# A change to a kernel

A Trainium2 kernel in raw Bass. Each change is traced through the code before it is run; then its result is given, and at the end why.

## The inputs

From the reference program:

~~~python
kernel_name = 'mk_xattn_ffn_d2_seqx_r8_39a107'
~~~

The reference program's inputs, by name, type and shape:

~~~text
x: float32 [64, 64, 256]
ctx_1024: float32 [64, 64, 128]
fside_BxSx2_0: float32 [64, 64, 2]
L0_xattn_Wq: float32 [256, 256]
L0_xattn_Wkv: float32 [128, 512]
L0_xattn_Wout: float32 [256, 256]
L0_xattn_bout: float32 [256]
L0_ffn_w_r: float32 [256]
L0_ffn_b_r: float32 []
L0_ffn_w1: float32 [256, 1024]
L0_ffn_b1: float32 [1024]
L0_ffn_w2: float32 [1024, 256]
L0_ffn_b2: float32 [256]
L1_xattn_Wq: float32 [256, 256]
L1_xattn_bq: float32 [256]
L1_xattn_Wk: float32 [128, 256]
L1_xattn_bk: float32 [256]
L1_xattn_Wv: float32 [128, 256]
L1_xattn_bv: float32 [256]
L1_xattn_Wkv_dca: float32 [128, 512]
L1_xattn_bkv_dca: float32 [512]
L1_xattn_qn_w: float32 [16]
L1_xattn_qn_b: float32 [16]
L1_xattn_kn_w: float32 [16]
L1_xattn_kn_b: float32 [16]
L1_xattn_kn_dca_w: float32 [16]
L1_xattn_kn_dca_b: float32 [16]
L1_xattn_Wo: float32 [256, 256]
L1_xattn_bo: float32 [256]
L1_ffn_gate_w: float32 [64, 256]
L1_ffn_wg: float32 [64, 256, 96]
L1_ffn_wu: float32 [64, 256, 96]
L1_ffn_wd: float32 [64, 96, 256]
~~~

## The kernel

This version passes the check below. Parts that the changes do not touch are left out, as marked.

~~~python
from contextlib import ExitStack
import numpy as np
import concourse.bass as bass
import concourse.mybir as mybir
F32 = mybir.dt.float32
U32 = mybir.dt.uint32
ALU = mybir.AluOpType
ACT = mybir.ActivationFunctionType
AX = mybir.AxisListType
P = 128
B, S, D = 64, 64, 256
C = 128
T = B * S
NT = T // P
KC = D // P
# ... lines 16 to 19 left out
HG0 = H0 // G0
NHP0 = H0 // 2
VW0 = 2 * HD0 + 2
ROPE_BASE = 10000.0
TWO_PI = 2.0 * np.pi
ROUND = 12582912.0
F = 1024
FC = F // P
KEEP = S // 2
NQ = NT // 2
H1, HD1 = 16, 16
DCA = 16
MAIN = S - DCA
HR1 = H1 // KC // 2
NHP1 = H1 // 2
VW1 = 2 * 2 * HD1 + 4
HEAD_EPS = 1e-6
E, TOPK, I, CAP = 64, 8, 96, 64
# ... lines 38 to 43 stand in the diff
        step(n, n // 2, n % 2, [0 <= n - k < tiles for k in range(depth)])
    for n in range(first):
        peeled(n)
    with eng.Fori(first // 2, tiles // 2) as i:
        for u in range(2):
            step(2 * i + u, i, u, [True] * depth)
    for n in range(tiles, tiles + depth - 1):
        peeled(n)
def later(t, n):
    return not isinstance(t, int) or t >= n
def tile_of(buf, t):
    return buf[:, t, :] if isinstance(t, int) else buf[:, bass.ds(t, 1), :].rearrange("p a d -> p (a d)")
def column_of(buf, t):
    return buf[:, t:t + 1] if isinstance(t, int) else buf[:, bass.ds(t, 1)]
def spread(ap, n):
    return ap.rearrange("p (a k) -> p a k", a=1).to_broadcast([ap.shape[0], n, ap.shape[1]])
def stretch(ap, n):
    return ap.rearrange("p (h a) -> p h a", a=1).to_broadcast([ap.shape[0], ap.shape[1], n])
def row_statistics(dve, k, done):
    mean_e, mean_o = k.raw[:, :, 1], k.raw[:, :, 4]
    dve.tensor_tensor(k.mean2[:, :], mean_e, mean_o, ALU.add).then_inc(done, 1)
    dve.tensor_tensor(k.apart[:, :], mean_e, mean_o, ALU.subtract).then_inc(done, 1)
    dve.tensor_tensor(k.square[:, :], k.raw[:, :, 2], k.raw[:, :, 5], ALU.add).then_inc(done, 1)
    dve.wait_ge(done, 2)
    dve.scalar_tensor_tensor(out=k.spread2[:, :], in0=k.apart[:, :], scalar=0.25, in1=k.apart[:, :],
                             op0=ALU.mult, op1=ALU.mult).then_inc(done, 1)
    dve.wait_ge(done, 4)
    dve.scalar_tensor_tensor(out=k.var[:, :], in0=k.square[:, :], scalar=1.0 / D, in1=k.spread2[:, :],
                             op0=ALU.mult, op1=ALU.add).then_inc(done, 1)
def row_scales(act, k, statistics_done, ln_done, scale_done):
    act.wait_ge(statistics_done, 5)
    act.activation(k.lnv[:, :], k.var[:, :], ACT.Ln, bias=k.ln_eps[:, 0:1]).then_inc(ln_done, 1)
    act.wait_ge(ln_done, 1)
    act.activation(k.rstd[:, :], k.lnv[:, :], ACT.Exp, scale=-0.5).then_inc(scale_done, 1)
def row_shifts(dve, k, scale_done, shift_done):
    dve.wait_ge(scale_done, 1)
    dve.scalar_tensor_tensor(out=k.nmr[:, :], in0=k.mean2[:, :], scalar=-0.5, in1=k.rstd[:, :],
                             op0=ALU.mult, op1=ALU.mult).then_inc(shift_done, 1)
# ... lines 82 to 88 left out
    def sb(self, name, shape, dt=F32):
        return self.stack.enter_context(self.nc.sbuf_tensor(name, shape, dt))
# ... lines 91 to 96 left out
def first_attention(nc, ins, k, bank):
    with ExitStack() as stack:
# ... lines 99 to 112 left out
        xn_t = z.sb("xn_t", [P, 2, KC, P])
# ... lines 114 to 134 left out
        b_turn, b_q, b_k, b_v, b_s, b_pr, b_o = bank(0), bank(1), bank(2), bank(3), [bank(4), bank(5)], bank(6), bank(7)
# ... lines 136 to 149 left out
        def _(sp):
            for dst, src in consts:
                sp.dma_start(dst, src).then_inc(a_const, 16)
            def load(t, i, u):
                if later(t, 2):
                    sp.wait_ge(ctx_in[u], 16 * i)
                    sp.wait_ge(a_v, t - 1)
                    sp.wait_ge(a_k, t - 1)
                sp.dma_start(ctx_t[:, u, :], ins["ctx_t"][:, bass.ds(t * P, P)]).then_inc(ctx_in[u], 16)
            for c, part_in in enumerate(x_in):
                part = slice(c * NT // len(x_in), (c + 1) * NT // len(x_in))
                sp.dma_start(k.xres[:, part, :], x_rows[:, part, :]).then_inc(part_in, 16)
            load(0, 0, 0)
            load(1, 0, 1)
            for dst, src in weights:
                sp.dma_start(dst, src).then_inc(a_weights, 16)
# ... lines 166 to 169 left out
        def _(pool):
# ... lines 171 to 180 left out
            def step(n, i, u, on):
                if on[0]:
                    t = n
                    pool.wait_ge(a_xn, t + 1)
                    pool.tensor_tensor(tile_of(k.xres, t), tile_of(k.xres, t), bo[:, :], ALU.add).then_inc(a_bias, 1)
                    pool.wait_ge(a_krot, t + 1)
                    if later(t, 2):
                        pool.wait_ge(a_s, G0 * (t - 1))
                    for g in range(G0):
                        pool.tensor_tensor(k_bd[:, u, g, :, :], spread(k_rot[:, u, g, :], HG0),
                                           stretch(head_mask[:, :], S), ALU.mult).then_inc(a_kbd, 1)
            pipelined(pool, step, NT, 4)
        @block.tensor
        def _(pe):
# ... lines 195 to 237 left out
            def step(n, i, u, on):
# ... lines 239 to 243 left out
                if on[3]:
# ... lines 245 to 247 left out
                    pe.wait_ge(a_xnTc, n if on[0] else NT)
# ... lines 249 to 287 left out
                if on[0]:
# ... lines 289 to 291 left out
                    project(b_q, [lambda c, g: wq[:, c, g * 64:(g + 1) * 64], lambda c, g: wq_sw[:, c, g * 64:(g + 1) * 64]],
                            lambda c, b: xn_t[:, u, c, b * S:(b + 1) * S], KC).then_inc(a_q, 1)
# ... lines 294 to 299 left out
        def _(act):
            act.wait_ge(a_const, 16 * len(consts))
            for c in range(NANG):
                tiles = slice(c * BANK // S, (c + 1) * BANK // S)
                act.wait_ge(a_wrapped, c + 1)
                act.activation(sin_t[:, tiles, :].rearrange("p t s -> p (t s)"), ang[:, c % 2, :], ACT.Sin,
                               scale=sign[:, 0:1]).then_inc(a_sin, 1)
# ... lines 307 to 312 left out
            def step(n, i, u, on):
                t, tv, a, f = n, n - 1, n - 2, n - 3
                v = 1 - u
                def exps(g):
                    act.wait_ge(a_prT, G0 * a + g + 1)
                    if later(a, 1):
                        act.wait_ge(a_pv, G0 * (a - 1) + g + 1)
                    act.activation(pr_t[:, g, :, :].rearrange("p j q -> p (j q)"), b_pr[:, :], ACT.Exp).then_inc(a_exp, 1)
                if on[3]:
                    act.wait_ge(a_attT, f + 1)
                    act.activation(att_t[:, v, :, :].rearrange("p c q -> p (c q)"), b_turn[:, 0:D],
                                   ACT.Copy).then_inc(a_attTc, 1)
                if on[2]:
                    exps(0)
                if on[1]:
                    act.wait_ge(a_v, tv + 1)
                    if later(tv, 2):
                        act.wait_ge(a_pv, G0 * (tv - 1))
                    vp = b_v[:, :].rearrange("p (b n h d) -> p b n h d", b=2, n=NHP0, h=2)
                    for h in range(2):
                        act.activation(v_bd[64 * h:64 * h + 64, v, :, :, h * HD0:(h + 1) * HD0],
                                       vp[64 * h:64 * h + 64, :, :, h, :], ACT.Copy).then_inc(a_vbd, 1)
                if on[2]:
                    exps(1)
                if on[0]:
                    act.wait_ge(a_xnT, t + 1)
                    act.activation(xn_t[:, u, :, :].rearrange("p c q -> p (c q)"), b_turn[:, 0:D],
                                   ACT.Copy).then_inc(a_xnTc, 1)
                if on[2]:
                    exps(2)
                    exps(3)
# ... lines 344 to 440 left out
def kept_feed_forward(nc, ins, k, bank):
    with ExitStack() as stack:
# ... lines 443 to 532 left out
        def _(act):
# ... lines 534 to 536 left out
            def step(n, i, u, on):
                q, m = n, n - 1
                v = 1 - u
                if on[1]:
                    for c in range(FC):
                        act.wait_ge(f_h, FC * m + (c // 4) * 4 + 4)
                        if c == 0 and later(m, 2):
                            act.wait_ge(f_y, m - 1)
                        act.activation(hid[:, v, c, :], b_h[c // 4][:, (c % 4) * P:(c % 4 + 1) * P], ACT.Gelu_apprx_tanh,
                                       bias=k.b1[:, c:c + 1]).then_inc(f_gelu, 1)
                if on[0]:
                    act.wait_ge(f_xsT, q + 1)
                    if later(q, 2):
                        act.wait_ge(f_h, FC * (q - 1))
                    act.activation(xs_t[:, u, :, :].rearrange("p c s -> p (c s)"), b_xs[:, 0:KC * P],
                                   ACT.Copy).then_inc(f_xsTc, 1)
                    act.wait_ge(f_pickT, q + 1)
                    if later(q, 2):
                        act.wait_ge(f_returned, 2 * (q - 1))
                    act.activation(pick_t[:, u, :, :].rearrange("p j s -> p (j s)"), b_pick[:, 0:2 * P],
                                   ACT.Copy).then_inc(f_pickTc, 1)
            pipelined(act, step, NQ, 3)
        @block.vector
        def _(dve):
# ... lines 561 to 564 left out
            def step(n, i, u, on):
# ... lines 566 to 587 left out
                if on[0]:
                    for j in range(2):
                        t = 2 * q + j
                        row, own = b_row[:, j * P:(j + 1) * P], score[:, u, j:j + 1]
# ... lines 592 to 623 left out
def second_attention(nc, ins, k, bank):
    with ExitStack() as stack:
# ... lines 626 to 629 left out
        xn_t = z.sb("g_xn_t", [P, 2, KC, P])
# ... lines 631 to 659 left out
        b_turn, b_qk, b_v, b_pr = bank(0), bank(1), bank(2), bank(3)
# ... lines 661 to 685 left out
        def _(pool):
# ... lines 687 to 694 left out
            for h in range(2):
                rows = slice(64 * h, 64 * h + 64)
                for kind in range(2):
                    w = 4 * HD1 + 2 * kind + h
                    for u in range(2):
                        ones = v_bd[rows, u, :, :, w:w + 1].rearrange("p b n a -> p (b n) a")
                        pool.tensor_scalar(ones, ones, k.kind[rows, kind:kind + 1], None, ALU.add).then_inc(g_fill, 1)
                pool.wait_ge(g_fill, 4 + 4 * (h + 1))
            pool.wait_ge(g_obias, 1)
            def step(n, i, u, on):
                t, tk, w = n, n - 1, n - 3
                v = 1 - u
                if on[0]:
                    pool.wait_ge(g_xn_s, t + 1)
                    pool.tensor_tensor(tile_of(k.xres, t), tile_of(k.xres, t), out_bias[:, :], ALU.add).then_inc(g_bias, 1)
                if on[1]:
                    pool.wait_ge(g_kt, 2 * tk + 2)
                    if later(tk, 2):
                        pool.wait_ge(g_s, tk - 1)
                    pool.tensor_tensor(
                        k_bd[:, v, :, :, :, :].rearrange("p c b h s -> p (c b) h s"),
                        k_t[:, v, :, :].rearrange("p c (b a s) -> p (c b) a s", b=2, a=1).to_broadcast([P, 2 * KC, HR1, S]),
                        k.head_mask1[:, :].rearrange("p (a h e) -> p a h e", a=1, e=1).to_broadcast([P, 2 * KC, HR1, S]),
                        ALU.mult).then_inc(g_kbd, 1)
                if on[3]:
                    pool.wait_ge(g_div, w + 1)
                    if later(w, 2):
                        pool.wait_ge(g_attT, w - 1)
                    pool.tensor_tensor(att[:, v, :].rearrange("p (n w) -> p n w", n=NHP1),
                                       halves[:, v, :, 0:2, :].rearrange("p n w d -> p n (w d)"),
                                       halves[:, v, :, 2:4, :].rearrange("p n w d -> p n (w d)"), ALU.add).then_inc(g_att_s, 1)
# ... lines 726 to 834 left out
        def _(act):
# ... lines 836 to 839 left out
            def step(n, i, u, on):
                t, tk, a, w, f = n, n - 1, n - 2, n - 3, n - 4
                v = 1 - u
                def exps(e):
# ... lines 844 to 846 left out
                    act.activation(pr_t[:, e, :, :].rearrange("p j q -> p (j q)"), b_pr[:, :], ACT.Exp).then_inc(g_exp, 1)
# ... lines 848 to 854 left out
                if on[1]:
                    act.wait_ge(g_var_s, tk + 1)
                    act.activation(hlnv[:, v, :], var[:, v, :], ACT.Ln, scale=1.0 / HD1, bias=head_eps[:, 0:1]).then_inc(g_hln, 1)
# ... lines 858 to 860 left out
                    act.activation(hrstd[:, v, :], hlnv[:, v, :], ACT.Exp, scale=-0.5).then_inc(g_hrstd_s, 1)
                if on[0]:
# ... lines 863 to 865 left out
                    act.activation(xn_t[:, u, :, :].rearrange("p c q -> p (c q)"), b_turn[:, 0:D], ACT.Copy).then_inc(g_xnTc, 1)
                if on[3]:
                    exps(1)
                if on[4]:
# ... lines 870 to 872 left out
                    act.activation(att_t[:, u, :, :].rearrange("p c q -> p (c q)"), b_turn[:, 0:D], ACT.Copy).then_inc(g_attTc, 1)
                if on[1]:
# ... lines 875 to 878 left out
                    act.activation(q_t[:, v, :, :].rearrange("p c q -> p (c q)"), b_qk[:, 0:D], ACT.Identity,
                                   scale=k.norms[:, 0:1], bias=k.norms[:, 1:2]).then_inc(g_qt, 1)
                    for kind, cols, _ in kinds:
                        act.activation(k_t[:, v, :, :].rearrange("p c (b s) -> p (c b) s", b=2)[:, :, cols],
                                       b_qk[:, D:2 * D].rearrange("p (c s) -> p c s", s=S)[:, :, cols], ACT.Identity,
                                       scale=k.norms[:, 2 + 2 * kind:3 + 2 * kind],
                                       bias=k.norms[:, 3 + 2 * kind:4 + 2 * kind]).then_inc(g_kt, 1)
                if on[2]:
# ... lines 887 to 889 left out
                    for h in range(2):
                        rows = slice(64 * h, 64 * h + 64)
                        act.activation(v_bd[rows, u, :, :, 0:4 * HD1].rearrange("p b n (e f d) -> p f e (b n) d", e=2, f=2)[:, h],
                                       b_v[rows, :].rearrange("p (e m d) -> p e m d", e=2, d=HD1), ACT.Copy).then_inc(g_vc, 1)
            pipelined(act, step, NT, DEPTH)
        @block.vector
        def _(dve):
# ... lines 897 to 900 left out
            dve.tensor_tensor(out_bias[:, :], b_v[:, 0:D], k.bo1[:, :], ALU.add).then_inc(g_obias, 1)
            def step(n, i, u, on):
                t, tk, a, w, f = n, n - 1, n - 2, n - 3, n - 4
                v = 1 - u
                if on[0]:
                    if later(t, 2):
                        dve.wait_ge(g_xnT, t - 1)
                    dve.tensor_scalar(xn[:, u, :], tile_of(k.xres, t), column_of(k.rstd, t), column_of(k.nmr, t),
                                      ALU.mult, ALU.add).then_inc(g_xn_s, 1)
                if on[1]:
                    dve.wait_ge(g_sq_s, tk + 1)
                    dve.tensor_reduce(var[:, v, :], sq[:, v, :].rearrange("p (h d) -> p h d", d=HD1), AX.X, ALU.add).then_inc(g_var_s, 1)
                if on[2]:
# ... lines 914 to 916 left out
                    for kind, cols, _ in kinds:
                        dve.tensor_reduce(top[:, kind, :], sc[:, :, cols], AX.X, ALU.max).then_inc(g_top_s, 1)
                if on[1]:
# ... lines 920 to 922 left out
                    dve.tensor_tensor(hat[:, v, :].rearrange("p (h d) -> p h d", d=HD1), qk[:, v, :].rearrange("p (h d) -> p h d", d=HD1),
                                      stretch(hrstd[:, v, :], HD1), ALU.mult).then_inc(g_hat_s, 1)
                if on[2]:
                    if later(a, 2):
                        dve.wait_ge(g_prT, 2 * a - 2)
                    for kind, cols, count in kinds:
                        dve.wait_ge(g_top_s, 2 * a + kind + 1)
                        dve.tensor_tensor(su[:, :, cols], sc[:, :, cols], stretch(top[:, kind, :], count), ALU.subtract).then_inc(g_sub_s, 1)
                if on[4]:
                    dve.wait_ge(g_out, f + 1)
                    dve.wait_ge(g_bias, f + 1)
                    dve.tensor_tensor(tile_of(k.xres, f), b_turn[:, D:2 * D], tile_of(k.xres, f), ALU.add).then_inc(g_x3, 1)
                if on[3]:
                    o3 = b_o[:, :].rearrange("p (n w) -> p n w", w=P)
                    dve.wait_ge(g_pv, w + 1)
                    dve.reciprocal(rcp[:, :, :], o3[:, :, 4 * HD1:VW1]).then_inc(g_rcp_s, 1)
                if on[4]:
                    dve.wait_ge(g_x3, f + 1)
                    dve.bn_stats(tile_of(k.raw, f), tile_of(k.xres, f)).then_inc(g_raw_s, 1)
                if on[3]:
                    dve.wait_ge(g_rcp_s, w + 1)
                    if later(w, 2):
                        dve.wait_ge(g_att_s, w - 1)
                    dve.tensor_tensor(halves[:, v, :, :, :],
                                      o3[:, :, 0:4 * HD1].rearrange("p n (w d) -> p n w d", d=HD1),
                                      rcp[:, :, :].rearrange("p n (w a) -> p n w a", a=1).to_broadcast([P, NHP1, 4, HD1]),
                                      ALU.mult).then_inc(g_div, 1)
                if on[0]:
                    dve.wait_ge(g_qkp, t + 1)
                    if later(t, 2):
                        dve.wait_ge(g_hat_s, t - 1)
                    dve.tensor_tensor(qk[:, u, :], b_qk[:, :], k.wcen[:, 4 * D:6 * D], ALU.add).then_inc(g_qk_s, 1)
            pipelined(dve, step, NT, DEPTH)
            dve.wait_ge(g_raw_s, NT)
        inner.close()
        z.end()
# ... lines 959 to 1085 stand in the diff
    with ExitStack() as stack:
        z = Scope(nc, stack)
        best = z.sb("s_best", [P, CAP])
        best_t = z.sb("s_best_t", [CAP, P])
        both = z.sb("s_both", [E, P])
        first = z.sb("s_first", [E, 2, CAP])
        value = z.sb("s_value", [P, NP_E])
        empty, name = z.sb("s_empty", [P, NP_E]), z.sb("s_name", [P, NP_E])
        (s_max, s_rep, s_turn, s_turnc, s_back, s_backc, s_max2, s_rep2, s_dup, s_last, s_value_s, s_empty_s,
         s_name_s, s_token, s_move
         ) = z.sems(
             "s_max s_rep s_turn s_turnc s_back s_backc s_max2 s_rep2 s_dup s_last s_value_s s_empty_s s_name_s "
             "s_token s_move")
        rounds = CAP // 8
        inner = stack.enter_context(ExitStack())
        block = inner.enter_context(nc.Block())
        def first_of(dve, found, best, max_done, rep_done):
            for r in range(rounds):
                if r:
                    dve.wait_ge(rep_done, r)
                dve.max(best[:, 8 * r:8 * r + 8], found).then_inc(max_done, 1)
                if r < rounds - 1:
                    dve.wait_ge(max_done, r + 1)
                    dve.match_replace(found, best[:, 8 * r:8 * r + 8], found, 0.0).then_inc(rep_done, 1)
        @block.vector
        def _(dve):
            first_of(dve, k.found[:, :], best, s_max, s_rep)
            dve.wait_ge(s_backc, 1)
            first_of(dve, both[:, :], first[:, 0, :], s_max2, s_rep2)
            dve.wait_ge(s_max2, rounds)
            dve.tensor_copy(first[:, 1, :], first[:, 0, :]).then_inc(s_dup, 1)
            dve.wait_ge(s_last, 1)
            for h in range(2):
                rows = slice(64 * h, 64 * h + 64)
                dve.tensor_copy(value[rows, :], bank(2)[rows, 0:E].rearrange("p (j e) -> p j e", e=2)[:, :, h]).then_inc(s_value_s, 1)
            dve.wait_ge(s_value_s, 2)
            dve.tensor_scalar(empty[:, :], value[:, :], 0.0, k.row_number[:, 0:1], ALU.is_equal, ALU.mult).then_inc(s_empty_s, 1)
            dve.tensor_scalar(name[:, :], value[:, :], -1.0, float(T), ALU.mult, ALU.add).then_inc(s_name_s, 1)
            dve.wait_ge(s_empty_s, 1)
            dve.wait_ge(s_name_s, 1)
            dve.tensor_tensor(k.token[:, :], empty[:, :], name[:, :], ALU.add).then_inc(s_token, 1)
            dve.wait_ge(s_token, 1)
            dve.tensor_scalar(k.move[:, :], k.token[:, :], -1.0, k.spare_row[:, 0:1], ALU.mult, ALU.add).then_inc(s_move, 1)
            dve.wait_ge(s_move, 1)
        @block.tensor
        def _(pe):
            pe.wait_ge(s_max, rounds)
            pe.transpose(bank(0)[0:CAP, 0:P], best[:, :], k.ident[:, :]).then_inc(s_turn, 1)
            pe.wait_ge(s_turnc, 1)
            for h in range(2):
                m = pe.transpose(bank(1)[0:E, h * CAP:(h + 1) * CAP], best_t[:, h * E:(h + 1) * E], k.ident[0:CAP, 0:CAP])
            m.then_inc(s_back, 1)
            pe.wait_ge(s_dup, 1)
            pe.transpose(bank(2)[:, 0:E], first[:, :, :].rearrange("e a c -> e (a c)"), k.ident[0:E, 0:E]).then_inc(s_last, 1)
        @block.scalar
        def _(act):
            act.wait_ge(s_turn, 1)
            act.activation(best_t[:, :], bank(0)[0:CAP, 0:P], ACT.Copy).then_inc(s_turnc, 1)
            act.wait_ge(s_back, 1)
            act.activation(both[:, :], bank(1)[0:E, 0:P], ACT.Copy).then_inc(s_backc, 1)
        inner.close()
        z.end()
def experts(nc, ins, k, bank, out, table):
    with ExitStack() as stack:
# ... lines 1150 to 1163 left out
        add = z.sb("e_add", [P, 2, D])
# ... lines 1165 to 1172 left out
        b_row, b_turn, b_gu, b_y, b_sum = bank(0), bank(1), [bank(2), bank(3)], bank(4), bank(5)
# ... lines 1174 to 1176 left out
        def _(sp):
            def load(j, i, u):
                if later(j, 2):
                    sp.wait_ge(w_in[u], 48 * i)
                    sp.wait_ge(e_y, j - 1)
# ... lines 1182 to 1185 left out
                sp.dma_start(w_d[:, u, :, :], ins["L1_ffn_wd"].rearrange("e i d -> i e d")[:, bass.ds(2 * j, 2), :]).then_inc(w_in[u], 16)
# ... lines 1187 to 1192 left out
        def _(pool):
            pool.memset(pace[:, :], 0.0).then_inc(e_pace_fill, 1)
            pool.wait_ge(e_pace_fill, 1)
            def step(n, i, u, on):
                if on[0]:
                    if later(n, 1):
                        pool.wait_ge(e_pace_get, n)
                    if later(n, 2):
                        pool.wait_ge(e_gotT, n - 1)
                        pool.wait_ge(e_wcol_s, 2 * (n - 1))
                    pool.wait_ge(e_idx_s, n + 1)
                    pool.tensor_tensor(pace[:, 0:1], pace[:, 2:3], pace[:, 2:3], ALU.add).then_inc(e_pace_get, 1)
                    pool.indirect_dma_start(out=got[:, u, :], out_offset=None, in_=table[:, :],
                                            in_offset=bass.IndirectOffsetOnAxis(ap=idx[:, u:u + 1], axis=0)).then_inc(got_in[u], 16)
                if on[2]:
                    j = n - 2
                    if later(j, 1):
                        pool.wait_ge(e_pace_add, j)
                        pool.wait_ge(e_added, 16 * j)
                    pool.wait_ge(e_add_s, j + 1)
                    pool.tensor_tensor(pace[:, 1:2], pace[:, 2:3], pace[:, 2:3], ALU.add).then_inc(e_pace_add, 1)
                    pool.indirect_dma_start(out=out[:, :], out_offset=bass.IndirectOffsetOnAxis(ap=to[:, u:u + 1], axis=0),
                                            in_=add[:, u, :], in_offset=None, compute_op=ALU.add).then_inc(e_added, 16)
# ... lines 1216 to 1218 left out
        def _(pe):
            def step(n, i, u, on):
                v = 1 - u
                if on[2]:
                    j = n - 2
                    pe.wait_ge(e_part_s, j + 1)
                    if later(j, 1):
                        pe.wait_ge(e_add_s, j)
                    pe.matmul(b_sum[:, 0:D], twin[:, u, :], part[:, u, :], start=True, stop=True).then_inc(e_sum, 1)
                if on[0]:
                    pe.wait_ge(e_tok_s, n + 1)
                    if later(n, 1):
                        pe.wait_ge(e_twin_s, n)
                    pe.transpose(b_row[:, 0:P], tok[:, u:u + 1].to_broadcast([P, P]), k.ident[:, :]).then_inc(e_row, 1)
                if on[1]:
                    j = n - 1
                    pe.wait_ge(got_in[v], 16 * (i + u))
                    if later(j, 1):
                        pe.wait_ge(e_gotTc, j)
                    for c in range(KC):
                        m = pe.transpose(b_turn[:, c * P:(c + 1) * P], got[:, v, c * P:(c + 1) * P], k.ident[:, :])
                    m.then_inc(e_gotT, 1)
                    pe.wait_ge(e_gotTc, j + 1)
                    pe.wait_ge(w_in[v], 48 * (i + u))
                    if later(j, 2):
                        pe.wait_ge(e_hid_s, j - 1)
                    for w, o in ((w_g, 0), (w_u, P)):
                        for e in range(2):
                            for c in range(KC):
                                m = pe.matmul(b_gu[v][0:I, o + e * CAP:o + (e + 1) * CAP], w[:, v, e, c, :],
                                              got_t[:, v, c, e * CAP:(e + 1) * CAP], start=(c == 0), stop=(c == KC - 1))
                    m.then_inc(e_gu, 1)
                    pe.wait_ge(e_hid_s, j + 1)
                    if later(j, 1):
                        pe.wait_ge(e_part_s, j)
                    for e in range(2):
                        m = pe.matmul(b_y[e * CAP:(e + 1) * CAP, 0:D], hid[:, v, e * CAP:(e + 1) * CAP], w_d[:, v, e, :],
                                      start=True, stop=True)
                    m.then_inc(e_y, 1)
            pipelined(pe, step, NP_E, 3)
        @block.scalar
        def _(act):
            act.preload_act_table(ACT.Silu)
            def step(n, i, u, on):
                v = 1 - u
                if on[2]:
                    j = n - 2
                    act.wait_ge(e_sum, j + 1)
                    if later(j, 2):
                        act.wait_ge(e_added, 16 * (j - 1))
                    act.activation(add[:, u, :], b_sum[:, 0:D], ACT.Copy).then_inc(e_add_s, 1)
                if on[1]:
                    j = n - 1
                    act.wait_ge(e_gotT, j + 1)
                    if later(j, 2):
                        act.wait_ge(e_gu, j - 1)
                    act.activation(got_t[:, v, :, :].rearrange("p c q -> p (c q)"), b_turn[:, 0:D], ACT.Copy).then_inc(e_gotTc, 1)
                    act.wait_ge(e_gu, j + 1)
                    if later(j, 2):
                        act.wait_ge(e_hid_s, j - 1)
                    act.activation(act_g[:, v, :], b_gu[v][0:I, 0:P], ACT.Silu).then_inc(e_silu, 1)
            pipelined(act, step, NP_E, 3)
        @block.vector
        def _(dve):
            def step(n, i, u, on):
                v = 1 - u
                if on[0]:
# ... lines 1286 to 1289 left out
                    dve.tensor_copy(tok[:, u:u + 1], column_of(k.token, n)).then_inc(e_tok_s, 1)
                    dve.tensor_copy(idx[:, u:u + 1], column_of(k.token, n)).then_inc(e_idx_s, 1)
                if on[1]:
# ... lines 1293 to 1296 left out
                    for h in range(2):
                        rows = slice(64 * h, 64 * h + 64)
                        dve.tensor_copy(wcol[rows, v:v + 1], got[rows, v, bass.ds(D + 2 * j + h, 1)]).then_inc(e_wcol_s, 1)
# ... lines 1300 to 1302 left out
                    dve.tensor_tensor(hid[:, v, :], act_g[:, v, :], b_gu[v][0:I, P:2 * P], ALU.mult).then_inc(e_hid_s, 1)
                if on[0]:
# ... lines 1305 to 1308 left out
                    dve.tensor_scalar(twin[:, u, :], b_row[:, 0:P], tok[:, u:u + 1], None, ALU.is_equal, ALU.add,
                                      accum_out=count[:, u:u + 1]).then_inc(e_twin_s, 1)
                    dve.wait_ge(e_twin_s, n + 1)
                    dve.tensor_scalar(again[:, u:u + 1], count[:, u:u + 1], -1.0, k.second[:, 0:1], ALU.add, ALU.mult).then_inc(e_again_s, 1)
# ... lines 1313 to 1315 left out
                    dve.scalar_tensor_tensor(out=to[:, u:u + 1], in0=column_of(k.move, n), scalar=again[:, u:u + 1], in1=tok[:, u:u + 1],
                                             op0=ALU.mult, op1=ALU.add).then_inc(e_to_s, 1)
                if on[1]:
# ... lines 1319 to 1322 left out
                    dve.tensor_scalar(part[:, v, :], b_y[:, 0:D], wcol[:, v:v + 1], None, ALU.mult).then_inc(e_part_s, 1)
# ... lines 1324 to 1328 left out
def program(nc, ins, out, table):
    with ExitStack() as stack:
        z = Scope(nc, stack)
        psum = stack.enter_context(nc.psum_tensor("bank", [P, 8 * BANK], F32))
        def bank(first, count=1):
            return psum[:, first * BANK:(first + count) * BANK]
        k = Shared()
        k.xres = z.sb("xres", [P, NT, D])
# ... lines 1337 to 1339 left out
        k.rstd, k.nmr = z.sb("rstd", [P, NT]), z.sb("nmr", [P, NT])
        k.ident = z.sb("ident", [P, P])
# ... lines 1342 to 1346 left out
        k.same, k.earlier, k.slot = z.sb("same", [P, P]), z.sb("earlier", [P, P]), z.sb("slot", [P, 2 * KEEP])
# ... lines 1348 to 1357 left out
        k.later_loads += [
# ... lines 1359 to 1361 left out
            (k.wcen[b * S + first:b * S + first + count, keys], over_rows(bias, count))
            for b in range(2) for first, count, bias in ((0, MAIN, ins["main_k_b"]), (MAIN, DCA, ins["L1_xattn_bkv_dca"][0:D]))] + [
# ... lines 1364 to 1368 left out
        k.gate = z.sb("gate", [P, KC, E])
        k.countdown = z.sb("countdown", [P, NT])
        k.row_number, k.spare_row, k.second = z.sb("row_number", [P, 1]), z.sb("spare_row", [P, 1]), z.sb("second", [P, 1])
        k.token, k.move = z.sb("token", [P, NP_E]), z.sb("move", [P, NP_E])
        k.later_loads += [
            (k.gate[:, :, :], ins["gate_t"].rearrange("(c p) e -> p c e", p=P)), (k.countdown[:, :], ins["countdown"]),
            (k.row_number[:, :], ins["row_number"]), (k.spare_row[:, :], ins["spare_row"]), (k.second[:, :], ins["second"])]
        first_attention(nc, ins, k, bank)
        kept_feed_forward(nc, ins, k, bank)
        second_attention(nc, ins, k, bank)
        with nc.sbuf_tensor("found", [P, T // 2], F32) as found:
            k.found = found
            route(nc, ins, k, bank, out, table)
            fill_slots(nc, ins, k, bank)
        experts(nc, ins, k, bank, out, table)
def shape_constants():
    p = np.arange(P)
    d = p % HD0
    freq = (ROPE_BASE ** (-np.arange(2, dtype=np.float32) / 2)).astype(np.float32)
    freq4 = np.zeros((4, P), np.float32)
    freq4[2 * (p // 64) + d // 4, p] = freq[(d % 4) // 2]
    same = (p[:, None] // S == p // S).astype(np.float32)
    kept = np.arange(2 * KEEP)
    return {
        "ident": np.eye(P, dtype=np.float32),
        "freq4": freq4,
        "rope_sign": np.where(d % 2 == 0, -1.0, 1.0).astype(np.float32)[:, None],
# ... lines 1396 to 1402 stand in the diff
        "same_batch": same,
        "earlier": same * (p[None, :] < p[:, None]).astype(np.float32),
        "slot": np.where(p[:, None] // S == kept // KEEP, kept % KEEP, -1).astype(np.float32),
    }
def swap_pairs(w):
    return np.ascontiguousarray(w.reshape(w.shape[0], -1, 2)[:, :, ::-1].reshape(w.shape))
def by_parity(w):
    return np.ascontiguousarray(w.reshape(w.shape[0], NHP1, 2, HD1).transpose(0, 2, 1, 3).reshape(w.shape[0], D))
def lay_out(a):
    laid = {n: v for n, v in a.items() if n not in ("ctx_1024", "fside_BxSx2_0", "L0_ffn_b_r", "L0_ffn_b1")}
    laid["ctx_t"] = np.ascontiguousarray(a["ctx_1024"].reshape(T, C).T)
    laid["pos4"] = np.ascontiguousarray(a["fside_BxSx2_0"].reshape(NT, 2, S, 2).transpose(1, 3, 0, 2).reshape(4, NT * S))
    laid["wq_swapped"] = swap_pairs(a["L0_xattn_Wq"])
    laid["wk_swapped"] = swap_pairs(a["L0_xattn_Wkv"][:, 0:D])
    laid["ffn_b1_columns"] = np.ascontiguousarray(a["L0_ffn_b1"].reshape(FC, P).T)
    laid["ffn_b_r"] = a["L0_ffn_b_r"].reshape(1)
    for part, left, right in (("w", "L1_xattn_Wk", "L1_xattn_Wv"), ("b", "L1_xattn_bk", "L1_xattn_bv")):
        both = np.concatenate([np.asarray(laid.pop(left)), np.asarray(laid.pop(right))], axis=-1)
        heads = both.reshape(both.shape[:-1] + (H1, 2, HD1))
        for n, name in enumerate(("main_k_", "main_v_")):
            laid[name + part] = np.ascontiguousarray(heads[..., n, :]).reshape(both.shape[:-1] + (D,))
    laid["main_v_w"] = by_parity(laid["main_v_w"])
    laid["dca_v_w"] = by_parity(laid["L1_xattn_Wkv_dca"][:, D:2 * D])
    laid["value_bias_columns"] = np.ascontiguousarray(
        np.concatenate([laid.pop("main_v_b").reshape(KC, P), laid["L1_xattn_bkv_dca"][D:2 * D].reshape(KC, P)]).T)
    laid["gate_t"] = np.ascontiguousarray(laid.pop("L1_ffn_gate_w").T)
    laid["head_norms"] = np.ascontiguousarray(np.stack(
        [np.tile(a[f"L1_xattn_{n}"], P // HD1) for n in ("qn_w", "qn_b", "kn_w", "kn_b", "kn_dca_w", "kn_dca_b")], axis=1))
    laid.update(shape_constants())
    return laid
def kernel(**inputs):
# ... lines 1434 to 1436 left out
    laid = lay_out({n: np.asarray(v) for n, v in inputs.items()})
    arrays = {f"in_{n}": np.ascontiguousarray(v) for n, v in laid.items()}
    ins = {n: nc.dram_tensor(f"in_{n}", v.shape, mybir.dt.from_np(v.dtype), kind="ExternalInput").ap()
           for n, v in laid.items()}
    out = nc.dram_tensor("out", [T + P, D], F32, kind="ExternalOutput").ap()
    table = nc.dram_tensor("table", [T + P, ROW], F32, kind="Internal").ap()
    program(nc, ins, out, table)
    r = run_bass_kernel_spmd(nc, [arrays], core_ids=[0])
    return r.results[0]["out"][0:T].reshape(B, S, D)
~~~

## The check

Each version is built for the chip and then run in the instruction-level simulator with its race detector on. The run must end, and the outputs must be finite and agree with the reference within bounds. A version can fail by a data race, a semaphore race, a deadlock, NaN or inf, wrong values, a read of memory that it has not written, or a refusal by the build. The simulator fills memory that was never written with NaN and refuses most reads of bytes that still belong to an earlier tile.

## Change 1, to the kernel above

~~~diff
--- before.py
+++ after.py
@@ -38,6 +38,8 @@
 NP_E = E // 2
 ROW = D + E
 TAKEN = -3.0e38
+GT = 4
+ROWS_R = 4
 def pipelined(eng, step, tiles, depth):
     first = depth + depth % 2
     def peeled(n):
@@ -959,127 +961,167 @@
 def route(nc, ins, k, bank, out, table):
     with ExitStack() as stack:
         z = Scope(nc, stack)
-        row = z.sb("r_row", [P, 2, ROW])
-        xn_t = z.sb("r_xn_t", [P, 2, KC, P])
-        best = z.sb("r_best", [P, 2, TOPK])
-        neg = z.sb("r_neg", [P, 2])
-        marked = z.sb("r_marked", [P, 2, E])
-        ex = z.sb("r_ex", [P, 2, E])
-        chosen = z.sb("r_chosen", [P, 2, E])
-        total, share = z.sb("r_total", [P, 2]), z.sb("r_share", [P, 2])
-        vals = z.sb("r_vals", [P, 2 * E])
+        row = z.sb("r_row", [P, ROWS_R, GT, ROW])
+        xn_t = z.sb("r_xn_t", [P, 2, GT, KC, P])
+        best = z.sb("r_best", [P, 2, GT, TOPK])
+        neg = z.sb("r_neg", [P, 2, GT])
+        marked = z.sb("r_marked", [P, 2, GT, E])
+        ex = z.sb("r_ex", [P, 2, GT, E])
+        chosen = z.sb("r_chosen", [P, 2, GT, E])
+        total, share = z.sb("r_total", [P, 2, GT]), z.sb("r_share", [P, 2, GT])
+        vals = z.sb("r_vals", [P, 2, GT, E])
         zero = z.sb("r_zero", [P, ROW])
         (r_fill, r_stats, r_rowln, r_rowrstd, r_rownmr, r_xn, r_xnT, r_xnTc, r_log, r_best_s, r_neg_s,
-         r_marked_s, r_ex_s, r_chosen_s, r_share_s, r_w, r_vals_s, r_valsT, r_found, r_row0, r_row1, r_x3,
-         r_pad
+         r_marked_s, r_ex_s, r_vals_s, r_chosen_s, r_total_s, r_share_s, r_w, r_valsT, r_found,
+         r_row0, r_row1, r_row2, r_row3, r_x3, r_pad
          ) = z.sems(
              "r_fill r_stats r_rowln r_rowrstd r_rownmr r_xn r_xnT r_xnTc r_log r_best_s r_neg_s r_marked_s r_ex_s "
-             "r_chosen_s r_share_s r_w r_vals_s r_valsT r_found r_row0 r_row1 r_x3 r_pad")
-        row_out = [r_row0, r_row1]
-        b_turn, b_log, b_vals = bank(0), [bank(1), bank(2)], bank(3)
-        def tile_at(i, u, stage):
-            if stage == 1:
-                return i if u else i - 1 + NT // 2
-            return i - stage // 2 + u * (NT // 2)
+             "r_vals_s r_chosen_s r_total_s r_share_s r_w r_valsT r_found r_row0 r_row1 r_row2 r_row3 r_x3 r_pad")
+        row_out = [r_row0, r_row1, r_row2, r_row3]
+        b_turn, b_log, b_vals = [bank(0), bank(1)], [bank(2), bank(3)], [bank(4), bank(5)]
+        groups = NT // GT
+        def tile_in(g, j):
+            return 2 * g + j // 2 + (j % 2) * (NT // 2)
+        def rows_of(dram, g, h):
+            first = (2 * g + h * (NT // 2)) * P
+            return dram[first:first + 2 * P, :].rearrange("(t p) d -> p t d", p=P)
         inner = stack.enter_context(ExitStack())
         block = inner.enter_context(nc.Block())
         @block.sync
         def _(sp):
-            sp.dma_start(out[0:T, :].rearrange("(t p) d -> p t d", p=P), k.xres[:, :, :]).then_inc(r_x3, 16)
             sp.wait_ge(r_fill, 1)
             sp.dma_start(out[T:T + P, :], zero[:, 0:D]).then_inc(r_pad, 16)
             sp.dma_start(table[T:T + P, :], zero[:, :]).then_inc(r_pad, 16)
-            def step(n, i, u, on):
-                if on[1]:
-                    m, v, t = n - 1, 1 - u, tile_at(i, u, 1)
-                    sp.wait_ge(r_w, m + 1)
-                    sp.dma_start(table[bass.ds(t * P, P), :], row[:, v, :]).then_inc(row_out[v], 16)
-            pipelined(sp, step, NT, 2)
-            for v in range(2):
-                sp.wait_ge(row_out[v], 16 * (NT // 2))
+            for g in range(groups):
+                for h in range(2):
+                    first = 2 * g + h * (NT // 2)
+                    sp.dma_start(rows_of(out, g, h), k.xres[:, first:first + 2, :]).then_inc(r_x3, 16)
+                sp.wait_ge(r_xn, GT * (g + 1))
+                sp.wait_ge(r_w, g + 1)
+                for h in range(2):
+                    sp.dma_start(rows_of(table, g, h), row[:, g % ROWS_R, h::2, :]).then_inc(row_out[g % ROWS_R], 16)
+            for v in range(ROWS_R):
+                sp.wait_ge(row_out[v], 32 * (groups // ROWS_R))
             sp.wait_ge(r_pad, 32)
-            sp.wait_ge(r_x3, 16)
+            sp.wait_ge(r_x3, 32 * groups)
         @block.gpsimd
         def _(pool):
             pool.memset(zero[:, :], 0.0).then_inc(r_fill, 1)
+            for g in range(groups):
+                v = g % 2
+                pool.wait_ge(r_share_s, g + 1)
+                pool.wait_ge(r_chosen_s, g + 1)
+                if g >= ROWS_R:
+                    pool.wait_ge(row_out[g % ROWS_R], 32 * (g // ROWS_R))
+                pool.tensor_tensor(row[:, g % ROWS_R, :, D:ROW], chosen[:, v, :, :], stretch(share[:, v, :], E),
+                                   ALU.mult).then_inc(r_w, 1)
         @block.tensor
         def _(pe):
-            def step(n, i, u, on):
-                if on[2] and u == 1:
-                    pe.wait_ge(r_vals_s, n - 1)
-                    if later(n - 2, 2):
-                        pe.wait_ge(r_found, i - 1)
-                    pe.transpose(b_vals[:, 0:P], vals[:, :], k.ident[:, :]).then_inc(r_valsT, 1)
-                if on[0]:
-                    pe.wait_ge(r_xn, n + 1)
-                    if later(n, 1):
-                        pe.wait_ge(r_xnTc, n)
-                    for c in range(KC):
-                        m = pe.transpose(b_turn[:, c * P:(c + 1) * P], row[:, u, c * P:(c + 1) * P], k.ident[:, :])
-                    m.then_inc(r_xnT, 1)
-                    pe.wait_ge(r_xnTc, n + 1)
-                    if later(n, 2):
-                        pe.wait_ge(r_marked_s, n - 1)
-                        pe.wait_ge(r_ex_s, n - 1)
-                    for c in range(KC):
-                        m = pe.matmul(b_log[u][:, 0:E], xn_t[:, u, c, :], k.gate[:, c, :], start=(c == 0), stop=(c == KC - 1))
+            for n in range(groups + 3):
+                g = n
+                if g < groups:
+                    for j in range(GT):
+                        pe.wait_ge(r_xn, GT * g + j + 1)
+                        if j % 2 == 0 and g:
+                            pe.wait_ge(r_xnTc, 2 * (g - 1) + j // 2 + 1)
+                        for c in range(KC):
+                            m = pe.transpose(b_turn[j // 2][:, ((j % 2) * KC + c) * P:((j % 2) * KC + c + 1) * P],
+                                             row[:, g % ROWS_R, j, c * P:(c + 1) * P], k.ident[:, :])
+                        if j % 2:
+                            m.then_inc(r_xnT, 1)
+                g = n - 1
+                if 0 <= g < groups:
+                    v = g % 2
+                    pe.wait_ge(r_xnTc, 2 * g + 2)
+                    if g >= 2:
+                        pe.wait_ge(r_marked_s, GT * (g - 1))
+                        pe.wait_ge(r_ex_s, GT * (g - 1))
+                    for j in range(GT):
+                        for c in range(KC):
+                            m = pe.matmul(b_log[v][:, j * E:(j + 1) * E], xn_t[:, v, j, c, :], k.gate[:, c, :],
+                                          start=(c == 0), stop=(c == KC - 1))
                     m.then_inc(r_log, 1)
-            pipelined(pe, step, NT, 3)
+                g = n - 3
+                if 0 <= g < groups:
+                    v = g % 2
+                    pe.wait_ge(r_vals_s, g + 1)
+                    if g >= 2:
+                        pe.wait_ge(r_found, g - 1)
+                    for p in range(GT // 2):
+                        m = pe.transpose(b_vals[v][:, p * P:(p + 1) * P],
+                                         vals[:, v, 2 * p:2 * p + 2, :].rearrange("p j e -> p (j e)"), k.ident[:, :])
+                    m.then_inc(r_valsT, 1)
         @block.scalar
         def _(act):
             row_scales(act, k, r_stats, r_rowln, r_rowrstd)
-            def step(n, i, u, on):
-                if on[1]:
-                    m, v = n - 1, 1 - u
-                    act.wait_ge(r_neg_s, m + 1)
-                    act.wait_ge(r_marked_s, m + 1)
-                    if later(m, 2):
-                        act.wait_ge(r_chosen_s, m - 1)
-                    act.activation(ex[:, v, :], b_log[v][:, 0:E], ACT.Exp, bias=neg[:, v:v + 1]).then_inc(r_ex_s, 1)
-                if on[2] and u == 1:
-                    act.wait_ge(r_valsT, i)
-                    act.activation(k.found[:, bass.ds((i - 1) * P, P)], b_vals[:, 0:P], ACT.Copy).then_inc(r_found, 1)
-                if on[0]:
-                    act.wait_ge(r_xnT, n + 1)
-                    if later(n, 2):
-                        act.wait_ge(r_log, n - 1)
-                    act.activation(xn_t[:, u, :, :].rearrange("p c q -> p (c q)"), b_turn[:, 0:D], ACT.Copy).then_inc(r_xnTc, 1)
-            pipelined(act, step, NT, 3)
+            def normalise(g):
+                act.wait_ge(r_rownmr, 1)
+                if g >= ROWS_R:
+                    act.wait_ge(row_out[g % ROWS_R], 32 * (g // ROWS_R))
+                for j in range(GT):
+                    t = tile_in(g, j)
+                    act.activation(row[:, g % ROWS_R, j, 0:D], tile_of(k.xres, t), ACT.Identity, bias=column_of(k.nmr, t),
+                                   scale=column_of(k.rstd, t)).then_inc(r_xn, 1)
+            normalise(0)
+            for n in range(groups + 3):
+                g = n
+                if g < groups:
+                    for h in range(2):
+                        act.wait_ge(r_xnT, 2 * g + h + 1)
+                        act.activation(xn_t[:, g % 2, 2 * h:2 * h + 2, :, :].rearrange("p j c q -> p (j c q)"),
+                                       b_turn[h][:, :], ACT.Copy).then_inc(r_xnTc, 1)
+                if n + 1 < groups:
+                    normalise(n + 1)
+                g = n - 1
+                if 0 <= g < groups:
+                    v = g % 2
+                    act.wait_ge(r_neg_s, g + 1)
+                    act.wait_ge(r_log, g + 1)
+                    act.wait_ge(r_marked_s, GT * (g + 1))
+                    if g >= 2:
+                        act.wait_ge(r_chosen_s, g - 1)
+                    for j in range(GT):
+                        act.activation(ex[:, v, j, :], b_log[v][:, j * E:(j + 1) * E], ACT.Exp,
+                                       bias=neg[:, v, j:j + 1]).then_inc(r_ex_s, 1)
+                g = n - 3
+                if 0 <= g < groups:
+                    act.wait_ge(r_valsT, g + 1)
+                    act.activation(k.found[:, g * 2 * P:(g + 1) * 2 * P], b_vals[g % 2][:, 0:2 * P], ACT.Copy).then_inc(r_found, 1)
         @block.vector
         def _(dve):
             row_statistics(dve, k, r_stats)
             row_shifts(dve, k, r_rowrstd, r_rownmr)
-            def step(n, i, u, on):
-                if on[1]:
-                    dve.wait_ge(r_log, n)
-                if on[0]:
-                    t = tile_at(i, u, 0)
-                    if later(n, 2):
-                        dve.wait_ge(row_out[u], 16 * i)
-                        dve.wait_ge(r_xnT, n - 1)
-                    dve.tensor_scalar(row[:, u, 0:D], tile_of(k.xres, t), column_of(k.rstd, t), column_of(k.nmr, t),
-                                      ALU.mult, ALU.add).then_inc(r_xn, 1)
-                if on[1]:
-                    m, v, t = n - 1, 1 - u, tile_at(i, u, 1)
-                    dve.max(best[:, v, :], b_log[v][:, 0:E]).then_inc(r_best_s, 1)
-                    dve.wait_ge(r_best_s, m + 1)
-                    if later(m, 2):
-                        dve.wait_ge(r_ex_s, m - 1)
-                    dve.tensor_scalar(neg[:, v:v + 1], best[:, v, 0:1], -1.0, None, ALU.mult).then_inc(r_neg_s, 1)
-                    dve.match_replace(marked[:, v, :], best[:, v, :], b_log[v][:, 0:E], TAKEN).then_inc(r_marked_s, 1)
-                    dve.wait_ge(r_marked_s, m + 1)
-                    if v == 0 and later(m, 2):
-                        dve.wait_ge(r_valsT, i)
-                    dve.tensor_scalar(vals[:, E * v:E * v + E], marked[:, v, :], TAKEN, column_of(k.countdown, t),
-                                      ALU.is_equal, ALU.mult).then_inc(r_vals_s, 1)
-                    dve.wait_ge(r_ex_s, m + 1)
-                    dve.scalar_tensor_tensor(out=chosen[:, v, :], in0=marked[:, v, :], scalar=TAKEN, in1=ex[:, v, :],
-                                             op0=ALU.is_equal, op1=ALU.mult, accum_out=total[:, v:v + 1]).then_inc(r_chosen_s, 1)
-                    dve.wait_ge(r_chosen_s, m + 1)
-                    dve.reciprocal(share[:, v:v + 1], total[:, v:v + 1]).then_inc(r_share_s, 1)
-                    dve.wait_ge(r_share_s, m + 1)
-                    dve.tensor_scalar(row[:, v, D:ROW], chosen[:, v, :], share[:, v:v + 1], None, ALU.mult).then_inc(r_w, 1)
-            pipelined(dve, step, NT, 3)
+            for n in range(1, groups + 2):
+                g = n - 1
+                if g < groups:
+                    v = g % 2
+                    dve.wait_ge(r_log, g + 1)
+                    for j in range(GT):
+                        dve.max(best[:, v, j, :], b_log[v][:, j * E:(j + 1) * E]).then_inc(r_best_s, 1)
+                    dve.wait_ge(r_best_s, GT * (g + 1))
+                    if g >= 2:
+                        dve.wait_ge(r_ex_s, GT * (g - 1))
+                    dve.tensor_scalar(neg[:, v, :], best[:, v, :, 0], -1.0, None, ALU.mult).then_inc(r_neg_s, 1)
+                    for j in range(GT):
+                        dve.match_replace(marked[:, v, j, :], best[:, v, j, :], b_log[v][:, j * E:(j + 1) * E],
+                                          TAKEN).then_inc(r_marked_s, 1)
+                g = n - 2
+                if g >= 0:
+                    v = g % 2
+                    dve.wait_ge(r_marked_s, GT * (g + 1))
+                    if g >= 2:
+                        dve.wait_ge(r_valsT, g - 1)
+                        dve.wait_ge(r_w, g - 1)
+                    dve.scalar_tensor_tensor(out=vals[:, v, :, :], in0=marked[:, v, :, :], scalar=TAKEN,
+                                             in1=stretch(k.countdown[:, GT * g:GT * g + GT], E),
+                                             op0=ALU.is_equal, op1=ALU.mult).then_inc(r_vals_s, 1)
+                    dve.wait_ge(r_ex_s, GT * (g + 1))
+                    dve.scalar_tensor_tensor(out=chosen[:, v, :, :], in0=marked[:, v, :, :], scalar=TAKEN,
+                                             in1=ex[:, v, :, :], op0=ALU.is_equal, op1=ALU.mult).then_inc(r_chosen_s, 1)
+                    dve.wait_ge(r_chosen_s, g + 1)
+                    dve.tensor_reduce(total[:, v, :], chosen[:, v, :, :], AX.X, ALU.add).then_inc(r_total_s, 1)
+                    dve.wait_ge(r_total_s, g + 1)
+                    dve.reciprocal(share[:, v, :], total[:, v, :]).then_inc(r_share_s, 1)
         inner.close()
         z.end()
 def fill_slots(nc, ins, k, bank):
@@ -1396,7 +1438,7 @@
         "head_mask0": (((p % 64) // HD0)[:, None] == np.arange(HG0)).astype(np.float32) / np.sqrt(np.float32(HD0)),
         "head_mask1": ((p % 64 // HD1)[:, None] == np.arange(HR1)).astype(np.float32) * np.float32(HD1) ** np.float32(-0.5),
         "key_kind": np.stack([p % S < MAIN, p % S >= MAIN], axis=1).astype(np.float32),
-        "countdown": (T - P * np.arange(NT)[None, :] - p[:, None]).astype(np.float32),
+        "countdown": (T - P * np.arange(NT).reshape(2, NT // 2).T.reshape(1, NT) - p[:, None]).astype(np.float32),
         "row_number": p[:, None].astype(np.float32),
         "spare_row": (T + p)[:, None].astype(np.float32),
         "second": (p >= CAP)[:, None].astype(np.float32),
~~~

### Trace

1. Hunks in order.
- Constants `GT = 4` and `ROWS_R = 4` are added.
- `route`'s buffers gain a group dimension. `row` becomes `[P, 4, 4, 320]`, and `xn_t`, `best`, `marked`, `ex`, `chosen` and `vals` become 2 slots of 4 tiles.
- The semaphore list gains `r_total_s`, `r_row2` and `r_row3`.
- PSUM becomes `b_turn` on banks 0-1, `b_log` on 2-3 and `b_vals` on 4-5.
- sync copies `out` and `table` per group.
- gpsimd now scales `chosen` into `row`, and scalar now normalises `row`.
- tensor and vector loops are unrolled over 8 groups.
- `countdown` is permuted.

2. Names and sizes. The 26 names in the tuple and in the string run in the same order: `r_ex_s r_vals_s r_chosen_s r_total_s r_share_s r_w r_valsT r_found r_row0..3 r_x3 r_pad`. The scope's buffers come to about 38 KiB per partition, up from about 8 KiB. The other known large residents are `xres` at 32 KiB and `found` at 8 KiB. The full total cannot be formed, since allocations are left out.

3. Do tile order and countdown agree? `tile_in(g, j)` gives 2g, 2g+16, 2g+1, 2g+17. The new countdown order is 0,16,1,17,..., so column 4g+j holds tile 2g + j//2 + 16(j%2). For g=3: 6,22,7,23 both ways. `stretch(k.countdown[:, GT*g:GT*g+GT], E)` is [P,4,64], like `marked[:, v, :, :]`. The printed code has no other reader of `countdown`.

4. Does `found` keep its layout? Before, column block i held tiles i and i+16 on the two partition halves. Now pair p of group g holds tiles 2g+p and 2g+p+16, written at `g*2*P + p*P`, which is block 2g+p. The last group ends at 8*256 = 2048 = T//2. Same layout.

5. Table rows. `rows_of(table, g, h)` starts at tile 2g+16h and spans two tiles. `row[:, g % ROWS_R, h::2, :]` takes j=h and h+2, which are tiles 2g+16h and 2g+1+16h. For g=7, h=1: tiles 30 and 31, ending at row 4096. The partition stays in dim 0. Every tile is written once, and the `out` copies follow the same formula.

6. DMA counts. Each `row_out` slot serves groups r and r+4, two DMAs of 16 each, so 64 in total; the final wait is 32*(8//4)=64. Can the reuse wait for 32 be met early by group 4's DMAs? Those need `r_xn >= 20` and `r_w >= 5`, both behind scalar's and gpsimd's own waits for `row_out[0] >= 32`. So the full 32 comes only from group 0. `r_x3` receives 16 DMAs, 256 = 32*8, with one final wait. `r_pad` reaches 32.

7. Normalised rows. `act.wait_ge(r_rownmr, 1)` follows vector's wait on `r_rowrstd`, so both columns are ready. Who still reads slot 0 when `normalise(4)` writes it? The table DMA is covered by `row_out[0] >= 32`. That DMA followed `r_w >= 1`, hence share, chosen, `r_log >= 1` and the group-0 transposes on the tensor engine. All readers are ordered. Identity with per-partition scale and bias is a legal ACTIVATE form, `func(scale * in + bias)`. Its rounding can differ from vector's by a last bit, a small value risk only.

8. `b_turn`. The columns are `((j%2)*KC+c)*P`, ending at 512 floats, so one bank. For g=1, j=0 waits `r_xnTc >= 1` (bank 0 read) and j=2 waits 2 (bank 1 read). For g=7 the waits are 13 and 14. Scalar reads bank h after `r_xnT >= 2g+h+1`, while tensor may be writing only the other bank.

9. `xn_t[g%2]` is rewritten with no explicit `r_log` wait right before the copy. Can matmuls of group g-2 still be reading? They are issued at n=g-1, ahead of group g's transposes at n=g. The Trainium skill's TensorE page states that MATMULs start and complete in program order, so `r_xnT >= 2g+1` covers them.

10. `b_log`. Matmuls of group g≥2 wait for `r_marked_s >= 4(g-1)` and `r_ex_s >= 4(g-1)`, so every read of group g-2 is done. Exp waits `r_marked_s >= 4(g+1)`, which keeps scalar off the bank while vector reads it. Does `start` on j=1 damage j=0? The skill's PSUM page says it clears bits, not data. Group j=0 is already complete, so the four sums stand, each with its own columns.

11. Vector's small buffers.
- `neg[v]` is rewritten after `r_ex_s >= 4(g-1)`.
- `best[v]` is rewritten after the wait in trip n=g for `r_marked_s >= 4(g-1)`, behind its readers.
- `marked[v]` is rewritten at n=g+1, after n=g waited for `r_chosen_s >= g-1`. The vals read sits earlier in that FIFO queue.
- `vals[v]` waits for `r_valsT >= g-1`.
- `chosen` and `share` wait for `r_w >= g-1`, and that also covers `total` through `r_share_s`.
- `ex[v]` on scalar waits for `r_chosen_s >= g-1`.
- Reads follow waits: max to match_replace by `r_best_s >= 4(g+1)`, chosen to reduce by `r_chosen_s`, reduce to reciprocal by `r_total_s`.

12. gpsimd's multiply uses only SBUF operands: `chosen` [P,4,64], `share` stretched to [P,4,64], and the target `row[..., D:ROW]` with the same shape. It waits for both producers and, from g=4, for the slot's DMA. Group 7 waits `row_out[3] >= 32`. It writes columns no other engine touches.

13. `b_vals`. Tensor handles group g at n=g+3 after `r_vals_s >= g+1`, and from g=2 after `r_found >= g-1`, so bank g%2 has been evacuated. Scalar reads 256 columns after `r_valsT >= g+1`. Both loops run n=0..10, so g reaches 7. The vector loop runs n=1..9, covering both halves for groups 0..7.

14. Is there a cycle?
- First trips: `normalise(0)`, transposes 0, copies 0, `normalise(1)`. Tensor n=1 gives transposes 1 and logits 0, vector n=1 marks group 0, and scalar n=1 exponentiates it. Vector n=2 waits for `r_log >= 2`, supplied by tensor n=2, which needs `normalise(2)` from scalar n=1 and copies 1. It then finds `r_ex_s >= 4`.
- Middle: scalar n=3 calls `normalise(4)`, needing the group-0 DMA, hence vector n=2 and gpsimd 0, none of which need scalar n=3. Scalar n=6 calls `normalise(7)`, needing group 3's DMA. Vector n=5 supplies that from exp 3 at scalar n=4 and logits 4 at tensor n=5, whose inputs come from scalar n=4.
- Last: tensor n=10 needs `r_vals_s >= 8` from vector n=9, which needs exp 7 at scalar n=8, and `r_found >= 6` from scalar n=8. No wait points forward.

15. Weighing. No fault follows from the printed lines. The riskiest access is scalar's overwrite of a `row` slot, closed by `act.wait_ge(row_out[g % ROWS_R], 32 * (g // ROWS_R))`; next is the `xn_t` reuse, closed by tensor's completion order and `r_xnT`. Remaining doubts are the stepped slice, space that cannot be summed, and last-bit rounding before top-k. The forecast is a pass.

Verdict before the run: it passes the check (chance of passing: 86 in 100).

### Result

The version passed the check. It also gave the right result on a Trainium2 chip.

## Why change 1 passed

A near version failed with a data race:

~~~text
PsumBankConflict: PSUM bank conflict (core 0): DVE READ(bank) and the earlier PE WRITE(bank) both use PSUM bank 2, partitions 0-31, and nothing orders them: the earlier instruction is PE instruction #5822 and engine DVE is only synchronized with PE instructions through #5816.
Prior Instruction I-4432 :  PE Matmult out=[dt.float32@bank_set+1216:[[4096, 128], [1, 64]]] in=[dt.float32@gate_set+64:[[128, 128], [1, 64]], dt.float32@r_xn_t_set+896:[[2048, 128], [1, 128]]] start_tensor_calc=False stop_tensor_calc=True tile_size=(128, 128) tile_position=(0, 0)  update:S[r_log]++1
[cut]
~~~

From that version to this one:

~~~diff
--- before.py
+++ after.py
@@ -1041,5 +1041,5 @@
                             m = pe.matmul(b_log[v][:, j * E:(j + 1) * E], xn_t[:, v, j, c, :], k.gate[:, c, :],
                                           start=(c == 0), stop=(c == KC - 1))
-                        m.then_inc(r_log, 1)
+                    m.then_inc(r_log, 1)
                 g = n - 3
                 if 0 <= g < groups:
@@ -1077,5 +1077,5 @@
                     v = g % 2
                     act.wait_ge(r_neg_s, g + 1)
-                    act.wait_ge(r_log, GT * (g + 1))
+                    act.wait_ge(r_log, g + 1)
                     act.wait_ge(r_marked_s, GT * (g + 1))
                     if g >= 2:
@@ -1096,6 +1096,6 @@
                 if g < groups:
                     v = g % 2
+                    dve.wait_ge(r_log, g + 1)
                     for j in range(GT):
-                        dve.wait_ge(r_log, GT * g + j + 1)
                         dve.max(best[:, v, j, :], b_log[v][:, j * E:(j + 1) * E]).then_inc(r_best_s, 1)
                     dve.wait_ge(r_best_s, GT * (g + 1))
~~~

The easiest place to break is the logits bank. Four 64-column results share one bank, `b_log[v][:, j * E:(j + 1) * E]`, so a read of tile 0's columns can meet a write of tile 3's. Here `m.then_inc(r_log, 1)` sits after the whole `j` loop. Both `dve.wait_ge(r_log, g + 1)` before the first `dve.max` and scalar's `act.wait_ge(r_log, g + 1)` therefore mean that all eight matmuls of the group have finished. Reuse by group g+2 is held by `r_marked_s` and `r_ex_s`.

The near version incremented per tile and waited `GT * g + j + 1`. Its message names a PE write at offset 1216 = 2*512 + 192, that is bank 2, tile 3, with `start_tensor_calc=False`: the last matmul (#5822). Vector was synchronised only through #5816. If that is tile 0's second matmul, which is likely, the group's other six matmuls come after it and the reader is `dve.max` of tile 0. The columns are disjoint but the bank and partitions are the same.

The deciding rule is on the skill's PSUM page: two engines may not access one bank × quadrant at once, disjoint columns included. The message enforces it. The change also passed on the chip.

The trace in hindsight. The forecast was right, but no step closed the deciding risk. Step 10 orders reuse of `b_log` and keeps scalar off vector, yet never asks whether vector reads while the same group's later matmuls write; `r_log` is not quoted for it. Step 15 names other accesses as riskiest.

Step 12, "writes columns no other engine touches": the table DMA reads them through `row[:, g % ROWS_R, h::2, :]`, ordered by `r_w` and `row_out`. Step 14, `r_vals_s >= 8` "which needs exp 7": vals is issued before `dve.wait_ge(r_ex_s, GT * (g + 1))`, so only the rest of trip 9 needs it.

The result settles the doubts on space, the stepped slice and rounding. The space doubt rested on left-out allocations.

To carry over. When several tiles' matmul results are packed into the same partitions of one PSUM bank, check that the first reader on another engine waits for the last matmul of the whole bank, not only for its own columns, unless the later matmuls wait for that reader.
